# A change to a kernel

A Trainium2 kernel in raw Bass. Each change is traced through the code before it is run; then its result is given, and at the end why.

## The inputs

The reference program's inputs, by name, type and shape:

~~~text
L0_attn_a_hidden_states: float32 [4, 256, 512]
L0_attn_a_w_attn: float32 [512, 1536]
L0_attn_a_b_attn: float32 [1536]
L0_attn_a_w_proj: float32 [512, 512]
L0_attn_a_b_proj: float32 [512]
L0_attn_b_w_gate: float32 [1376, 512]
L0_attn_b_w_up: float32 [1376, 512]
L0_attn_b_w_down: float32 [512, 1376]
L0_ffn_gate_w: float32 [513, 3]
L0_ffn_gate_b: float32 [3]
L0_ffn_w1: float32 [3, 512, 512]
L0_ffn_b1: float32 [3, 512]
L0_ffn_w2: float32 [3, 512, 512]
L0_ffn_b2: float32 [3, 512]
~~~

## The kernel

This version passes the check below. Parts that the changes do not touch are left out, as marked.

~~~python
from contextlib import ExitStack
import numpy as np
import concourse.bass as bass
from concourse import mybir
F32 = mybir.dt.float32
BF16 = mybir.dt.bfloat16
U16 = mybir.dt.uint16
I32 = mybir.dt.int32
ALU = mybir.AluOpType
ACT = mybir.ActivationFunctionType
AX = mybir.AxisListType
P = 128
NEG = -1.0e30
EPS = 1e-5
TERMS = [(0, 0), (0, 1), (1, 0), (1, 1), (0, 2), (2, 0)]
BIAS_PARTS = 4
MAX_PARTS = 3
class Step:
    def __init__(self, var, mul, add):
        self.var, self.mul, self.add = var, mul, add
    def index(self):
        return self.var * self.mul + self.add
class Signal:
    def __init__(self, sem, per, credit=0):
        self.sem, self.per, self.credit = sem, per, credit
        self.waited = Signal.waits
    def count(self, step, k):
        if isinstance(step, Step):
            return step.var * (step.mul * self.per) + (step.add * self.per + k + self.credit)
        return step * self.per + (k + self.credit)
def need(eng, signal, step, k):
    if isinstance(step, int) and signal.count(step, k) <= 0:
        return
    eng.wait_ge(signal.sem, signal.count(step, k))
def need_apart(eng, signal, step, k):
    need(eng, signal, step, k)
    if not isinstance(step, int):
        eng.sem_inc(signal.waited, 1)
def shift(step, n):
    return Step(step.var, step.mul, step.add + n) if isinstance(step, Step) else step + n
class NormSignals:
    def __init__(self, sig, name):
        self.stat = sig(name + "_stat", 2)
        self.rstd = sig(name + "_rstd", 2)
        self.rows = sig(name + "_rows", 1)
class RouteSignals:
    def __init__(self, sig, name, E):
        self.logit = sig(name + "_logit", E, credit=1)
        self.mag = sig(name + "_mag", 1, credit=1)
        self.sums = sig(name + "_sums", 1)
        self.shifted = sig(name + "_shifted", 1)
        self.exp = sig(name + "_exp", 1)
        self.rank = sig(name + "_rank", 1)
        self.spread = sig(name + "_spread", 1)
        self.chain = sig(name + "_chain", 0)
        self.coef = sig(name + "_coef", 1)
class FFNSignals:
    def __init__(self, sig, name, E):
        self.row = sig(name + "_row", 1)
        self.hT_ps = sig(name + "_hT_ps", 1)
        self.hT = sig(name + "_hT", 1)
        self.pre = sig(name + "_pre", 2)
        self.fun = sig(name + "_fun", 6)
        self.mix = sig(name + "_mix", 8)
        self.aT_ps = sig(name + "_aT_ps", 2)
        self.aT = sig(name + "_aT", 2)
        self.y_ps = sig(name + "_y_ps", 1)
        self.y_add = sig(name + "_y_add", 1, credit=1)
        self.b2_add = sig(name + "_b2_add", E)
class MLPSignals:
    def __init__(self, sig, picks, slow):
# ... lines 72 to 80 left out
        self.pick = sig("mlp_pick", picks)
# ... lines 82 to 87 left out
        self.y_add = sig("mlp_y_add", 1, credit=1)
def index(step):
    return step.index() if isinstance(step, Step) else step
def tile_step(b, j, tiles):
    return b * tiles + j if isinstance(b, int) else Step(b, tiles, j)
def alibi_slopes(n):
    base = 2 ** (-2 ** (-(np.log2(n) - 3)))
    return (base ** np.arange(1, n + 1, dtype=np.float32)).astype(np.float32)
def bf16_parts(a, n):
    out = []
    for _ in range(n):
        top = (a.astype(np.float32).view(np.uint32) & 0xFFFF0000).view(np.float32)
        out.append((top.view(np.uint32) >> 16).astype(np.uint16))
        a = a - top.astype(np.float64)
    return out
def alibi_rows(H, S):
    ramp = alibi_slopes(H).astype(np.float64)[:, None] * np.arange(S, dtype=np.float64)[None, :]
    one = np.full((H, S), 0x3F80, np.uint16)
    k_rows, q_rows = [], []
    for kp, qp in zip(bf16_parts(ramp, BIAS_PARTS), bf16_parts(-ramp, BIAS_PARTS)):
        k_rows += [kp, one]
        q_rows += [one, qp]
    k_rows += [one] * MAX_PARTS
    return np.stack(k_rows), np.stack(q_rows)
def build(nc, x_in, w_attn, b_attn, w_proj, b_proj, w_gate, w_up, w_down,
          gate_w, gate_b, w1_in, b1_in, w2_in, b2_in, k_alibi, q_alibi, out, stop=None):
    B, S, D = x_in.shape
    H = k_alibi.shape[1]
    HD = D // H
    KC = D // P
    T = B * S // P
    TB = S // P
    E = w1_in.shape[0]
    I = w_gate.shape[0]
    IC = (I + P - 1) // P
    G = 4
    NG = H // G
    HT = D // P
    H8 = P // HD
    TROWS = len(TERMS) * HD
    SROWS = TROWS + 2 * BIAS_PARTS
    MROWS = SROWS + MAX_PARTS
    SCALE = 1.0 / HD
    KEEP = I - I // 2
    BITS = 31
    PROBES, FIRST_GUESS, STEP, AIM = 4, 0.78, 0.0011, KEEP - 8
    VISION = int(S * 0.3)
    assert TB == 2 and D == 512
    with ExitStack() as ctx:
        def sem(name):
            return ctx.enter_context(nc.semaphore(name))
        def sig(name, per, credit=0):
            return Signal(sem(name), per, credit)
        at = [32 * ((nc.sbuf_base + 31) // 32)]
        def sb(name, shape, dt, offset=None):
            size = {F32: 4, I32: 4, BF16: 2, U16: 2}[dt]
            n = size
            for s in shape[1:]:
                n *= s
            if offset is None:
                offset = at[0]
                at[0] += 32 * ((n + 31) // 32)
                assert at[0] <= nc.sbuf_usable_end, (name, at[0])
            return nc.alloc_sbuf_tensor_at(name, shape, dt, offset=offset)
# ... lines 152 to 162 left out
        NBIAS = 3 * D + D + E * D
# ... lines 164 to 258 left out
        ps = ctx.enter_context(nc.psum_tensor("ps", [P, 8, 512], F32))
# ... lines 260 to 271 left out
        k_out = sig("k_out", TB)
        tr_ps = sig("tr_ps", 4)
        part1 = sig("part1", 4)
        res1 = sig("res1", 4)
# ... lines 276 to 279 left out
        GHALF = NG // 2
# ... lines 281 to 285 left out
        nmT_ok = sig("nmT_ok", 1)
# ... lines 287 to 297 left out
        x_add = sig("x_add", TB, credit=TB)
        norm2, norm3, norm4 = NormSignals(sig, "norm2"), NormSignals(sig, "norm3"), NormSignals(sig, "norm4")
        route1, route2 = RouteSignals(sig, "route1", E), RouteSignals(sig, "route2", E)
        ffn1, ffn2 = FFNSignals(sig, "ffn1", E), FFNSignals(sig, "ffn2", E)
        SLOW = 1 + 4 * BITS + 8
        PICKS = 1 + 3 * (PROBES - 1) + 10
        mlp = MLPSignals(sig, PICKS, SLOW)
# ... lines 305 to 307 left out
        cuts = nc.dram_tensor("cuts", (2, 3, D, S), BF16, kind="Internal").ap()
# ... lines 309 to 317 left out
        ROW_BANK, CHECK_BANK, PROD_BANK, Y_BANK = 6, 7, (6, 7, 6), 7
        block = ctx.enter_context(nc.Block())
        @block.sync
        def _(sp):
# ... lines 322 to 332 left out
            sp.dma_start(wproj[:, :, :], w_proj.rearrange("(c p) n -> p c n", p=P)).then_inc(wproj_in, 16)
            def gather(b, before):
                for side in range(2):
                    need(sp, part3, b, 2 * side + 2)
# ... lines 337 to 339 left out
                for half in range(2):
                    need(sp, sT_ps, before, (half + 1) * GHALF)
                    hs = slice(half * H // 2, (half + 1) * H // 2)
                    for side, stack in enumerate((qst, kst)):
                        for t, term in enumerate(TERMS):
# ... lines 345 to 347 left out
                            ).then_inc(scat[half].sem, 16)
            def maxima(b):
                need(sp, nmT_ok, b, 1)
                for m in range(MAX_PARTS):
                    sp.dma_start(qst[SROWS + m:SROWS + m + 1, :, :],
                                 nmaxT[m * H:(m + 1) * H, :]).then_inc(nm_in.sem, 16)
# ... lines 354 to 400 left out
        def _(pool):
            nc.gpsimd.memset(ident[:, :], 0.0).then_inc(ident_ok, 1)
            nc.gpsimd.memset(neg_half[:, :], -0.5).then_inc(ident_ok, 1)
            pool.wait_ge(ident_ok, 2)
            nc.gpsimd.affine_select(out=ident[:, :], in_=ident[:, :], compare_op=ALU.not_equal, fill=1.0,
                                    base=0, pattern=[[-1, P]], channel_multiplier=1).then_inc(ident_ok, 1)
            nc.gpsimd.memset(ones16[:, :], 1.0).then_inc(ident_ok, 1)
            def constants():
                nc.gpsimd.memset(maskS[:, :], 0.0).then_inc(consts, 1)
                nc.gpsimd.memset(maskT[:, :], 0.0).then_inc(consts, 1)
                nc.gpsimd.memset(vision[:, :], 1.0).then_inc(consts, 1)
                nc.gpsimd.memset(ones32[:, :], 1.0).then_inc(consts, 1)
                nc.gpsimd.memset(first_row[:, :], 1.0).then_inc(consts, 1)
                nc.gpsimd.memset(v_ones[:, :, :, HD:2 * HD], 1.0).then_inc(consts, 1)
                pool.wait_ge(ident_ok, 3)
                nc.gpsimd.tensor_copy(ident16[:, :], ident[:, :]).then_inc(consts, 1)
                pool.wait_ge(consts, 5)
                nc.gpsimd.affine_select(out=maskS[:, :], in_=maskS[:, :], compare_op=ALU.is_ge, fill=NEG,
                                        base=0, pattern=[[-1, P]], channel_multiplier=1).then_inc(consts, 1)
                nc.gpsimd.affine_select(out=maskT[:, :], in_=maskT[:, :], compare_op=ALU.is_ge, fill=NEG,
                                        base=0, pattern=[[1, P]], channel_multiplier=-1).then_inc(consts, 1)
                nc.gpsimd.affine_select(out=vision[:, :], in_=vision[:, :], compare_op=ALU.is_ge, fill=0.0,
                                        base=VISION - 1, pattern=[[0, P]], channel_multiplier=-1).then_inc(consts, 1)
                nc.gpsimd.affine_select(out=first_row[:, :], in_=first_row[:, :], compare_op=ALU.is_ge, fill=0.0,
                                        base=0, pattern=[[0, P]], channel_multiplier=-1).then_inc(consts, 1)
                pool.wait_ge(consts, 10)
                nc.gpsimd.tensor_tensor(text[:, :], ones32[:, :], vision[:, :], ALU.subtract).then_inc(consts, 1)
                for i in range(1 + 2 * 8):
                    nc.gpsimd.memset(numbers[:, i:i + 1], float(i)).then_inc(bits_set, 1)
                for i in range(BITS):
                    nc.gpsimd.memset(bits[:, i:i + 1], 1 << (BITS - 1 - i)).then_inc(bits_set, 1)
            def ln(b):
                need_apart(pool, stat, b, 2 * TB)
                nc.gpsimd.tensor_scalar(spread[:, :], moments[:, :, 1], EPS, None, ALU.add).then_inc(rstd_ok.sem, 1)
                need(pool, rstd_ok, b, 1)
                nc.gpsimd.tensor_tensor(rstd[:, :], spread[:, :], neg_half[:, :], ALU.pow).then_inc(rstd_ok.sem, 1)
            def cut(b):
                for f in range(4):
                    side, pair = f // 2, f % 2
                    need(pool, part2, b, f + 1)
                    r = resid[:, f % 2, :].rearrange("p (h t) -> p h t", h=2)
                    nc.gpsimd.tensor_tensor(parts[:, side, 2, 2 * pair:2 * pair + 2, :], r,
                                            parts[:, side, 1, 2 * pair:2 * pair + 2, :], ALU.subtract
                                            ).then_inc(part3.sem, 1)
            def values(b):
                need(pool, qv_out, b, 2 * TB)
                need_apart(pool, pv_ps, b - 1, NG)
                nc.gpsimd.tensor_copy(v_ones[:, :, :, 0:HD],
                                      v_stage[:, :, :].rearrange("p j (h d) -> p j h d", d=HD)).then_inc(v_copy.sem, 1)
            def norm(signals, step):
                need_apart(pool, signals.stat, step, 2)
                nc.gpsimd.tensor_scalar(ln_spread[:, :], ln_moments[:, 1:2], EPS, None,
                                        ALU.add).then_inc(signals.rstd.sem, 1)
                need(pool, signals.rstd, step, 1)
                nc.gpsimd.tensor_tensor(ln_rstd[:, :], ln_spread[:, :], neg_half[:, 0:1],
                                        ALU.pow).then_inc(signals.rstd.sem, 1)
            ln(0)
            constants()
            cut(0)
            values(0)
            with pool.Fori(0, B - 1) as b:
                ln(b + 1)
                cut(b + 1)
                values(b + 1)
                for j in range(TB):
                    norm(norm2, tile_step(b, j, TB))
            for j in range(TB):
                norm(norm2, tile_step(B - 1, j, TB))
            if stop == 0:
                return
            def take_row(ffn, n, i, before):
                need(pool, before.rows, n, 1)
                need_apart(pool, ffn.hT_ps, shift(n, -2), 1)
                nc.gpsimd.tensor_copy(h_cur[:, i, :], h_all[:, index(n), :]).then_inc(ffn.row.sem, 1)
            def ffn_pool(ffn, before, after):
                for n in range(2):
                    take_row(ffn, n, n, before)
                with pool.Fori(0, T // 2 - 1) as b:
                    for i in range(2):
                        take_row(ffn, Step(b, 2, 2 + i), i, before)
                        if after is not None:
                            norm(after, Step(b, 2, i))
                if after is not None:
                    for n in range(T - 2, T):
                        norm(after, n)
            ffn_pool(ffn1, norm2, norm3)
            if stop == 1:
# ... lines 488 to 500 left out
        def _(act):
# ... lines 502 to 511 left out
            def project(b):
                for j in range(TB):
                    need(act, hT_ps, b, j + 1)
                    nc.scalar.copy(actT[:, :, j * P:(j + 1) * P],
                                   work[j].rearrange("p (c t) -> p c t", c=KC)).then_inc(hT_ok.sem, 1)
                for j in range(TB):
                    need(act, qkv_ps, b, 3 * j + 1)
                    nc.scalar.mul(qk_tok[:, j, 0:D], work[j % 2], SCALE).then_inc(qv_out.sem, 1)
                    need(act, qkv_ps, b, 3 * j + 3)
                    nc.scalar.copy(v_stage[:, j, :], work[j % 2]).then_inc(qv_out.sem, 1)
            def maxima(b):
                need(act, nmT_ps, b, 1)
                nc.scalar.copy(nmaxT[0:MAX_PARTS * H, :],
                               work[0].bitcast(BF16)[0:MAX_PARTS * H, 0:S]).then_inc(nmT_ok.sem, 1)
            def cut(b):
                for f in range(4):
                    side, pair = f // 2, f % 2
                    need(act, tr_ps, b, f + 1)
                    nc.scalar.copy(parts[:, side, 0, 2 * pair:2 * pair + 2, :],
                                   work[f % 2].rearrange("p (h t) -> p h t", h=2)).then_inc(part1.sem, 1)
                    if f >= 1:
                        second_part(b, f - 1)
                second_part(b, 3)
            def second_part(b, f):
                side, pair = f // 2, f % 2
                need(act, res1, b, f + 1)
                nc.scalar.copy(parts[:, side, 1, 2 * pair:2 * pair + 2, :],
                               resid[:, f % 2, :].rearrange("p (h t) -> p h t", h=2)).then_inc(part2.sem, 1)
            def attend(b):
                for g in range(NG):
                    need(act, sT_ps, b, g + 1)
                    if g >= 2:
                        need(act, pv_ps, b, g - 1)
                    nc.scalar.activation(probsT[:, g % 2, :].rearrange("p (k n) -> p k n", k=3), slot[g % 2],
                                         ACT.Exp).then_inc(exp_ok.sem, 1)
                for j in range(TB):
                    need(act, oT_ps, b, j + 1)
                    nc.scalar.copy(actT[:, :, j * P:(j + 1) * P],
                                   work[j].rearrange("p (c t) -> p c t", c=KC)).then_inc(oT_ok.sem, 1)
                for j in range(TB):
                    magnitudes(norm2, route1, tile_step(b, j, TB))
            def magnitudes(norm, route, step):
                need(act, norm.rows, step, 1)
                t = index(step)
                need(act, route.mag, shift(step, -1), 1)
                nc.scalar.activation(abs_junk[:, :], h_all[:, t, :], ACT.Abs,
                                     accum_out=abs_sum[:, bass.ds(t, 1)]).then_inc(route.mag.sem, 1)
            project(0)
            cut(0)
            with act.Fori(0, B - 1) as b:
                project(b + 1)
                maxima(b)
                cut(b + 1)
                attend(b)
            maxima(B - 1)
            attend(B - 1)
            if stop == 0:
                return
            def route_act(route):
                need(act, route.shifted, 0, 1)
                nc.scalar.activation(tiny[:, 10, :], tiny[:, 0, :], ACT.Exp).then_inc(route.exp.sem, 1)
            def functions(ffn, n, i, s):
                need(act, ffn.pre, n, s + 1)
                need(act, ffn.mix, shift(n, -1), 4 * (s + 1))
                x = ps[:, 2 * i + s, :]
                nc.scalar.activation(funs[:, s, 0, :], x, ACT.Tanh).then_inc(ffn.fun.sem, 1)
                nc.scalar.activation(funs[:, s, 1, :], x, ACT.Gelu).then_inc(ffn.fun.sem, 1)
                nc.scalar.activation(funs[:, s, 2, :], x, ACT.Tanh, scale=0.5).then_inc(ffn.fun.sem, 1)
# ... lines 580 to 593 left out
            def ffn_act(ffn):
                ffn_act_step(ffn, 0, 0, False, True, False)
                ffn_act_step(ffn, 1, 1, False, True, True)
                with act.Fori(0, T // 2 - 1) as b:
                    for i in range(2):
                        ffn_act_step(ffn, Step(b, 2, 2 + i), i, True, True, True)
                ffn_act_step(ffn, T, 0, True, False, True)
                ffn_act_step(ffn, T + 1, 1, True, False, False)
# ... lines 602 to 605 left out
            def rows_of(u):
                return min(P, I - u % IC * P)
# ... lines 608 to 616 left out
            def gate_act(n, i):
                need(act, mlp.hT_ps, n, 1)
                nc.scalar.copy(hT[:, i, :, :], ps[:, ROW_BANK, :].rearrange("p (c t) -> p c t", c=KC)
                               ).then_inc(mlp.hT.sem, 1)
            def sizes(n):
                need(act, mlp.gate, n, 1)
                need(act, mlp.prod, shift(n, -1), 3)
                need(act, mlp.slow, shift(n, -1), SLOW)
                nc.scalar.activation(mlp_s[:, :], gate_ps, ACT.Silu).then_inc(mlp.silu.sem, 1)
                need(act, mlp.silu, n, 1)
                nc.scalar.activation(mlp_size[:, :], mlp_s[:, :], ACT.Abs,
                                     accum_out=size_sum[:, :]).then_inc(mlp.size.sem, 1)
# ... lines 629 to 660 left out
        def _(dve):
            def ln(b, first):
                for j in range(TB):
                    x = x_sb[:, b * TB + j, :]
                    nc.vector.bn_stats(stats[:, j, :], x).then_inc(stat.sem, 1)
                need_apart(dve, stat, b, TB)
                for j in range(TB):
                    nc.vector.bn_aggr(moments[:, j, :], stats[:, j, :]).then_inc(stat.sem, 1)
                need(dve, rstd_ok, b, 2)
                for j in range(TB):
                    nc.vector.tensor_scalar(h_sb[:, j, :], x_sb[:, b * TB + j, :], moments[:, j, 0:1],
                                            rstd[:, j:j + 1], ALU.subtract, ALU.mult).then_inc(h_ok.sem, 1)
            def keys(b, j):
                need(dve, qkv_ps, b, 3 * j + 2)
                nc.vector.tensor_copy(qk_tok[:, j, D:2 * D], work[1 - j % 2]).then_inc(k_out.sem, 1)
            def residues(b):
                for f in range(4):
                    side, pair = f // 2, f % 2
                    need(dve, part1, b, f + 1)
                    if f >= 2:
                        need(dve, part3, b, f - 1)
                    r = resid[:, f % 2, :].rearrange("p (h t) -> p h t", h=2)
                    nc.vector.tensor_tensor(r, work[f % 2].rearrange("p (h t) -> p h t", h=2),
                                            parts[:, side, 0, 2 * pair:2 * pair + 2, :],
                                            ALU.subtract).then_inc(res1.sem, 1)
            def maxima(b, between):
                for g in range(NG):
                    need(dve, s_ps, b, g + 1)
                    sl = slot[g % 2]
                    nc.vector.tensor_reduce(nmax[:, 0, g * G:(g + 1) * G],
                                            sl[:, 0, :].rearrange("p (h k) -> p h k", h=G),
                                            AX.X, ALU.max, negate=True).then_inc(max_ok.sem, 1)
                    nc.vector.tensor_reduce(nmax[:, 1, g * G:(g + 1) * G],
                                            sl[:, 1:3, :].rearrange("p s (h k) -> p (s h) k", h=2),
                                            AX.X, ALU.max, negate=True).then_inc(max_ok.sem, 1)
                    between(g)
                need(dve, max_ok, b, 2 * NG)
                nc.vector.tensor_copy(nmax_p[:, :, 0, :], nmax[:, :, :]).then_inc(nm_cut.sem, 1)
                need(dve, nm_cut, b, 1)
                nc.vector.tensor_tensor(nmax_r[:, :, :], nmax[:, :, :], nmax_p[:, :, 0, :],
                                        ALU.subtract).then_inc(nm_cut.sem, 1)
                need(dve, nm_cut, b, 2)
                nc.vector.tensor_copy(nmax_p[:, :, 1, :], nmax_r[:, :, :]).then_inc(nm_cut.sem, 1)
                need(dve, nm_cut, b, 3)
                nc.vector.tensor_tensor(nmax_p[:, :, 2, :], nmax_r[:, :, :], nmax_p[:, :, 1, :],
                                        ALU.subtract).then_inc(nm_cut.sem, 1)
            def attend(b):
                def normalise(g):
                    need(dve, oTr_ps, b, g + 1)
                    o = work[g % 2][:, S:2 * S].rearrange("p (j h e) -> p j h e", j=TB, h=G)
                    nc.vector.reciprocal(rden[:, g % 2, :].rearrange("p (j h) -> p j h", j=TB),
                                         o[:, :, :, HD]).then_inc(rden_ok.sem, 1)
                    need(dve, rden_ok, b, g + 1)
                    r = rden[:, g % 2, :].rearrange("p (j h) -> p j h", j=TB).unsqueeze(3)
                    nc.vector.tensor_tensor(
                        o_tok[:, :, g * G * HD:(g + 1) * G * HD].rearrange("p j (h d) -> p j h d", h=G),
                        o[:, :, :, 0:HD], r.broadcast_to([P, TB, G, HD]), ALU.mult).then_inc(norm_ok.sem, 1)
                for g in range(NG):
                    need(dve, pv_ps, b, g + 1)
                    nc.vector.tensor_copy(outT[:, g % 2, :], work[g % 2][:, 0:S]).then_inc(outT_ok.sem, 1)
                    if g >= 1:
                        normalise(g - 1)
                normalise(NG - 1)
                for j in range(TB):
                    need(dve, y_ps, b, j + 1)
                    x = x_sb[:, b * TB + j, :]
                    nc.vector.tensor_tensor(x, work[j], x, ALU.add).then_inc(x_add.sem, 1)
                for j in range(TB):
                    t = tile_step(b, j, TB)
                    need_apart(dve, x_add, b, j + 1)
                    norm(norm2, t)
                    logit_rows(norm2, route1, t)
            def norm(signals, step):
                x = x_sb[:, index(step), :]
                nc.vector.bn_stats(ln_stats[:, :], x).then_inc(signals.stat.sem, 1)
                need_apart(dve, signals.stat, step, 1)
                nc.vector.bn_aggr(ln_moments[:, :], ln_stats[:, :]).then_inc(signals.stat.sem, 1)
                need(dve, signals.rstd, step, 2)
                nc.vector.tensor_scalar(h_all[:, index(step), :], x, ln_moments[:, 0:1], ln_rstd[:, :],
                                        ALU.subtract, ALU.mult).then_inc(signals.rows.sem, 1)
            def logit_rows(norm, route, step):
                need(dve, norm.rows, step, 1)
                t = index(step)
                for e in range(E):
                    need(dve, route.logit, step, e)
                    nc.vector.scalar_tensor_tensor(out=junk[:, :], in0=h_all[:, t, :], scalar=1.0,
                                                   in1=gate_v[:, 0:D, e], op0=ALU.mult, op1=ALU.mult,
                                                   accum_out=logits[:, t, e:e + 1]).then_inc(route.logit.sem, 1)
            def cut_bias(lo, hi, n):
                r = t = b_raw[0:65, lo:hi]
                nc.vector.tensor_copy(b_p1[0:65, lo:hi], r).then_inc(bias_cut, 1)
                dve.wait_ge(bias_cut, n + 1)
                nc.vector.tensor_tensor(t, r, b_p1[0:65, lo:hi], ALU.subtract).then_inc(bias_cut, 1)
                dve.wait_ge(bias_cut, n + 2)
                nc.vector.tensor_copy(b_p2[0:65, lo:hi], t).then_inc(bias_cut, 1)
                nc.vector.tensor_copy(bias3[0:1, lo:hi], b_p1[0:1, lo:hi]).then_inc(bias_cut, 1)
                dve.wait_ge(bias_cut, n + 3)
                nc.vector.tensor_copy(bias3[32:33, lo:hi], b_p2[32:33, lo:hi]).then_inc(bias_cut, 1)
                nc.vector.tensor_tensor(bias3[64:65, lo:hi], t[64:65], b_p2[64:65, lo:hi],
                                        ALU.subtract).then_inc(bias_cut, 1)
            nc.vector.memset(b_raw[0:65, :], 0.0).then_inc(bias_zero, 1)
            nc.vector.memset(bias3[0:65, :], 0.0).then_inc(bias_zero, 1)
            dve.sem_inc(x_add.sem, TB)
            dve.sem_inc(route1.logit.sem, 1)
            dve.sem_inc(route2.logit.sem, 1)
            dve.wait_ge(x_first, 16)
            ln(0, True)
            dve.wait_ge(bias_in, 48)
            dve.wait_ge(bias_zero, 2)
            cut_bias(B_ATTN, B_ATTN + 3 * D, 0)
            for j in range(TB):
                keys(0, j)
            residues(0)
            dve.wait_ge(bias_in2, 96)
            cut_bias(B_PROJ, NBIAS, 6)
            dve.wait_ge(x_rest, 16)
            dve.wait_ge(gate_in, 48)
            with dve.Fori(0, B - 1) as b:
                ln(b + 1, True)
                maxima(b, lambda g: keys(b + 1, (g - 2) // 3) if g in (2, 5) else None)
                residues(b + 1)
                attend(b)
            maxima(B - 1, lambda g: None)
            attend(B - 1)
            if stop == 0:
                return
            def route_dve(route):
                done = [0]
                def link(ins):
                    done[0] += 1
                    ins.then_inc(route.chain.sem, 1)
                    dve.wait_ge(route.chain.sem, done[0])
                def row(i, n):
                    return tiny[:, i, 0:n]
# ... lines 795 to 873 left out
            def finish(ffn, n, after, route):
                need(dve, ffn.y_ps, n, 1)
                t = index(n)
                x = x_sb[:, t, :]
                nc.vector.tensor_tensor(x, ps[:, 6, :], x, ALU.add).then_inc(ffn.y_add.sem, 1)
                need(dve, ffn.y_add, n, 1)
                for e in range(E):
                    nc.vector.scalar_tensor_tensor(out=x, in0=b2_row[:, e, :], scalar=coef_b2[:, t, e:e + 1], in1=x,
                                                   op0=ALU.mult, op1=ALU.add).then_inc(ffn.b2_add.sem, 1)
                    need_apart(dve, ffn.b2_add, n, e + 1)
                if after is not None:
                    norm(after, n)
            def ffn_dve_step(ffn, n, i, after, back, front, mid):
                if mid:
                    mix(ffn, shift(n, -1), 1 - i, 1)
                if back:
                    finish(ffn, shift(n, -2), after, None)
                if front:
                    mix(ffn, n, i, 0)
            def ffn_dve(ffn, after):
                dve.sem_inc(ffn.y_add.sem, 1)
                ffn_dve_step(ffn, 0, 0, after, False, True, False)
                ffn_dve_step(ffn, 1, 1, after, False, True, True)
                with dve.Fori(0, T // 2 - 1) as b:
                    for i in range(2):
                        ffn_dve_step(ffn, Step(b, 2, 2 + i), i, after, True, True, True)
                ffn_dve_step(ffn, T, 0, after, True, False, True)
                ffn_dve_step(ffn, T + 1, 1, after, True, False, False)
            route_dve(route1)
            ffn_dve(ffn1, norm3)
            if stop == 1:
                return
            def search(n):
                k = [0]
                def link(ins):
                    ins.then_inc(mlp.pick.sem, 1)
                    k[0] += 1
                    need_apart(dve, mlp.pick, n, k[0])
                need_apart(dve, mlp.size, n, 1)
                link(nc.vector.tensor_scalar(guess[:, :], size_sum[:, :], FIRST_GUESS / I, None, ALU.mult))
                for probe in range(PROBES - 1):
                    link(nc.vector.tensor_scalar(mlp_flag[:, :], mlp_size[:, :], guess[:, :], None, ALU.is_ge, ALU.add,
                                                 accum_out=cut_count[:, :]))
                    link(nc.vector.tensor_scalar(guess_step[:, :], cut_count[:, :], STEP, 1.0 - STEP * AIM,
                                                 ALU.mult, ALU.add))
                    link(nc.vector.tensor_tensor(guess[:, :], guess[:, :], guess_step[:, :], ALU.mult))
                link(nc.vector.tensor_scalar(mlp_flag[:, :], mlp_size[:, :], guess[:, :], None, ALU.is_ge, ALU.add,
                                             accum_out=cut_count[:, :]))
                link(nc.vector.tensor_scalar(short[:, :], cut_count[:, :], -1.0, float(KEEP), ALU.mult, ALU.add))
                link(nc.vector.tensor_copy(ladder[:, 0:1], guess[:, :]))
                need_apart(dve, mlp.prodT_ps, shift(n, -1), 3)
                link(nc.vector.scalar_tensor_tensor(out=mlp_prod[:, :], in0=mlp_size[:, :], scalar=guess[:, :],
                                                    in1=mlp_size[:, :], op0=ALU.is_lt, op1=ALU.mult))
                link(nc.vector.max(ladder[:, 1:9], mlp_prod[:, :]))
                link(nc.vector.scalar_tensor_tensor(out=mlp_prod[:, :], in0=mlp_prod[:, :], scalar=ladder[:, 8:9],
                                                    in1=mlp_prod[:, :], op0=ALU.is_lt, op1=ALU.mult))
                link(nc.vector.max(ladder[:, 9:17], mlp_prod[:, :]))
                link(nc.vector.scalar_tensor_tensor(out=pickout[:, :], in0=numbers[:, :], scalar=short[:, :],
                                                    in1=ladder[:, :], op0=ALU.is_equal, op1=ALU.mult,
                                                    accum_out=threshold[:, :]))
                link(nc.vector.tensor_scalar(mlp_flag[:, :], mlp_size[:, :], threshold[:, :], None, ALU.is_ge, ALU.add,
                                             accum_out=cut_count[:, :]))
                link(nc.vector.tensor_scalar(failed[:, :], cut_count[:, :], float(KEEP), None, ALU.not_equal))
                assert k[0] == PICKS, (k[0], PICKS)
            def product(n):
                need(dve, mlp.up, n, 1)
                nc.vector.tensor_tensor(mlp_prod[:, :], mlp_s[:, :], up_ps, ALU.mult).then_inc(mlp.prod.sem, 1)
                need(dve, mlp.prod, n, 1)
                nc.vector.tensor_tensor(mlp_prod[:, :], mlp_prod[:, :], mlp_flag[:, :], ALU.mult
                                        ).then_inc(mlp.prod.sem, 1)
                need_apart(dve, mlp.check, n, 1)
                nc.vector.tensor_copy(failures[0:1, :], check_ps).then_inc(mlp.prod.sem, 1)
                need_apart(dve, mlp.prod, n, 3)
                some = dve.value_load(failures[0:1, 0:1], min_val=0, max_val=P)
                with dve.If(some > 0):
# ... lines 949 to 951 left out
            def search_bits(n):
                nc.vector.memset(cut_at[:, :], 0).then_inc(mlp.slow.sem, 1)
                with dve.Fori(0, BITS) as bit:
                    def after(k):
                        dve.wait_ge(mlp.slow.sem, mlp.slow.count(n, 1) + (bit * 4 + k))
                    after(0)
                    nc.vector.tensor_tensor(cut_try[:, :], cut_at[:, :], bits[:, bass.ds(bit, 1)],
# ... lines 959 to 970 left out
                def link(ins):
                    ins.then_inc(mlp.slow.sem, 1)
                    k[0] += 1
                    if k[0] < SLOW:
                        need(dve, mlp.slow, n, k[0])
# ... lines 976 to 990 left out
            def mlp_finish(n, i):
                need(dve, mlp.y_ps, n, 1)
                x = x_sb[:, index(n), :]
                nc.vector.tensor_tensor(x, ps[:, Y_BANK, :], x, ALU.add).then_inc(mlp.y_add.sem, 1)
                need_apart(dve, mlp.y_add, n, 1)
                norm(norm4, n)
                logit_rows(norm4, route2, n)
            dve.sem_inc(mlp.y_add.sem, 1)
            dve.wait_ge(bits_set, BITS + 17)
            def mlp_dve_step(n, i, back):
                search(n)
                if back:
                    mlp_finish(shift(n, -1), 1 - i)
                product(n)
# ... lines 1005 to 1015 left out
        def _(pe):
            def biased(out_ap, at_col, first):
                return nc.tensor.matmul(out_ap, ones16[0:65, :], bias3[0:65, at_col:at_col + D], start=first, stop=False)
            def turn_rows(b):
                need(pe, h_ok, b, TB)
                for j in range(TB):
                    need(pe, x_add, b - 2, j + 1)
                    for c in range(KC):
                        m = nc.tensor.transpose(work[j][:, c * P:(c + 1) * P],
                                                h_sb[:, j, c * P:(c + 1) * P], ident[:, :])
                    m.then_inc(hT_ps.sem, 1)
            def project_part(b, j, n, wait_bias=None):
                w = work[(3 * j + n) % 2]
                if j == 0 and n == 0:
                    need(pe, hT_ok, b, 1)
                elif j == 0 and n == 1:
                    need(pe, hT_ok, b, 2)
                elif (j, n) in ((0, 2), (1, 1), (1, 2)):
                    need(pe, qv_out, b, {(0, 2): 1, (1, 1): 2, (1, 2): 3}[(j, n)])
                else:
                    need(pe, k_out, b, 1)
                for c in range(KC):
                    nc.tensor.matmul(w, actT[:, c, j * P:(j + 1) * P], wqkv[:, c, n * D:(n + 1) * D],
                                     start=(c == 0), stop=False)
                if wait_bias:
                    wait_bias()
                nc.tensor.matmul(w, ones16[0:65, :], bias3[0:65, B_ATTN + n * D:B_ATTN + (n + 1) * D],
                                 start=False, stop=True).then_inc(qkv_ps.sem, 1)
            def project(b, wait_bias):
                for j in range(TB):
                    for n in range(3):
                        project_part(b, j, n, wait_bias if (j, n) == (0, 0) else None)
            def turn(b, before):
                for f in range(4):
                    side, pair = f // 2, f % 2
                    if f == 0:
                        need(pe, qv_out, b, 3)
                        need(pe, k_out, b, 2)
                        need(pe, nmT_ok, before, 1)
                    elif f == 1:
                        need(pe, qv_out, b, 4)
                    else:
                        need(pe, res1, b, f - 1)
                    for i in range(2):
                        for j in range(TB):
                            m = nc.tensor.transpose(
                                work[f % 2][:, i * S + j * P:i * S + (j + 1) * P],
                                qk_tok[:, j, side * D + (2 * pair + i) * P:side * D + (2 * pair + i + 1) * P],
                                ident[:, :])
                    m.then_inc(tr_ps.sem, 1)
            def masked(bank, mask, cols):
                return nc.tensor.matmul(cols, ident16[:, :], mask, start=True, stop=False, skip_group_check=True)
            def diagonal(mask, n):
                return mask[:, :].unsqueeze(1).broadcast_to([P, n, P])
            def scores(b, between):
                for g in range(NG):
                    if g % GHALF == 0:
                        need(pe, scat[g // GHALF], b, scat[g // GHALF].per)
                    sl = slot[g % 2]
                    if g >= 2:
                        need(pe, max_ok, b, 2 * (g - 1))
                    nc.tensor.matmul(sl[:, 0, :].rearrange("p (h k) -> p h k", h=G), ident16[:, :], diagonal(maskS, G),
                                     start=True, stop=False, skip_group_check=True)
                    for s in range(2):
                        nc.tensor.matmul(sl[:, 1 + s, :].rearrange("p (h k) -> p h k", h=2)[:, :, P:S], ident16[:, :],
                                         diagonal(maskS, 2), start=True, stop=False, skip_group_check=True)
                    for i in range(G):
                        h = g * G + i
                        nc.tensor.matmul(sl[:, 0, i * P:(i + 1) * P], qst[0:SROWS, h, 0:P],
                                         kst[0:SROWS, h, 0:P], start=False, stop=True, skip_group_check=True)
                        m = nc.tensor.matmul(sl[:, 1 + i // 2, (i % 2) * S:(i % 2 + 1) * S],
                                             qst[0:SROWS, h, P:S], kst[0:SROWS, h, :],
                                             start=False, stop=True, skip_group_check=True)
                    m.then_inc(s_ps.sem, 1)
                    between(g)
            def maxima(b, wait_bank):
                need(pe, nm_cut, b, 4)
                wait_bank()
                for j in range(TB):
                    m = nc.tensor.transpose(work[0].bitcast(BF16)[0:MAX_PARTS * H, j * P:(j + 1) * P],
                                            nmax_p[:, j, :, :].rearrange("p m h -> p (m h)"), ident16[:, :])
                m.then_inc(nmT_ps.sem, 1)
# ... lines 1098 to 1128 left out
            def back(b, g):
                need(pe, outT_ok, b, g + 1)
                for j in range(TB):
                    m = nc.tensor.transpose(work[g % 2][:, S + j * P:S + (j + 1) * P],
                                            outT[:, g % 2, j * P:(j + 1) * P], ident[:, :])
                m.then_inc(oTr_ps.sem, 1)
            def attend(b, last):
                need(pe, nm_in, b, nm_in.per)
                need(pe, v_copy, b, 1)
                for g in range(NG + 2):
                    if g < NG:
                        scores_t(b, g)
                    if 1 <= g <= NG:
                        n = g - 1
                        if n >= 2:
                            need(pe, norm_ok, b, n - 1)
                        elif last:
                            need(pe, x_add, b - 1, TB)
                        else:
                            need(pe, res1, b + 1, 4)
                        weigh(b, n)
                    if g >= 2:
                        back(b, g - 2)
                need(pe, norm_ok, b, NG)
                for j in range(TB):
                    for c in range(KC):
                        m = nc.tensor.transpose(work[j][:, c * P:(c + 1) * P], o_tok[:, j, c * P:(c + 1) * P],
                                                ident[:, :])
                    m.then_inc(oT_ps.sem, 1)
                for j in range(TB):
                    need(pe, oT_ok, b, j + 1)
                    for c in range(KC):
                        nc.tensor.matmul(work[j], actT[:, c, j * P:(j + 1) * P], wproj[:, c, :],
                                         start=(c == 0), stop=False)
                    nc.tensor.matmul(work[j], ones16[0:65, :], bias3[0:65, B_PROJ:B_PROJ + D],
                                     start=False, stop=True).then_inc(y_ps.sem, 1)
            pe.wait_ge(ident_ok, 4)
            turn_rows(0)
            pe.wait_ge(wqkv_in, 16 * KC)
            project(0, lambda: pe.wait_ge(bias_cut, 6))
            pe.wait_ge(consts, 11)
            turn(0, -1)
            pe.wait_ge(alibi_in, 32)
            pe.wait_ge(wproj_in, 16)
            pe.wait_ge(bias_cut, 12)
            with pe.Fori(0, B - 1) as b:
                def between(g):
                    if g == 0:
                        turn_rows(b + 1)
                    elif g <= 3 * TB:
                        project_part(b + 1, (g - 1) // 3, (g - 1) % 3)
                scores(b, between)
                maxima(b, lambda: need(pe, k_out, b + 1, 2))
                turn(b + 1, b)
                attend(b, False)
            scores(B - 1, lambda g: None)
            maxima(B - 1, lambda: need(pe, x_add, B - 2, 1))
            attend(B - 1, True)
            if stop == 0:
                return
            def route_pe(route):
                need(pe, route.mag, T - 1, 1)
                first, second = abs_sum[:, 0:T:2], abs_sum[:, 1:T:2]
                nc.tensor.matmul(ps[:, 7, 0:B], vision[:, :], first, start=True, stop=True, skip_group_check=True)
                nc.tensor.matmul(ps[:, 7, B:2 * B], text[:, :], first, start=True, stop=False, skip_group_check=True)
                nc.tensor.matmul(ps[:, 7, B:2 * B], ones32[:, :], second, start=False, stop=True,
                                 skip_group_check=True).then_inc(route.sums.sem, 1)
                need(pe, route.rank, 0, 1)
                nc.tensor.matmul(ps[:, 7, 0:2 * E * B], first_row[:, :], tiny[:, 20, :].bitcast(BF16)[:, 0:2 * E * B],
                                 start=True, stop=True).then_inc(route.spread.sem, 1)
# ... lines 1199 to 1233 left out
            def expert_of(n):
                if isinstance(n, Step):
                    b = n.var + n.add // 2
                    return bass.ds(b, 1)
                return slice(n // 2, n // 2 + 1)
            def ffn_pe(ffn, route):
                need(pe, route.coef, 0, 1)
                ffn_pe_step(ffn, 0, 0, False, True)
                ffn_pe_step(ffn, 1, 1, False, True)
                with pe.Fori(0, T // 2 - 1) as b:
                    for i in range(2):
                        ffn_pe_step(ffn, Step(b, 2, 2 + i), i, True, True)
                ffn_pe_step(ffn, T, 0, True, False)
                ffn_pe_step(ffn, T + 1, 1, True, False)
# ... lines 1248 to 1269 left out
            def wide(first_bank, n_hT, w, signal):
                for q in range(0, I, D):
                    m = min(D, I - q)
                    for c in range(KC):
                        last = nc.tensor.matmul(ps[:, first_bank + q // D, 0:m], hT[:, n_hT, c, :], w[:, c, q:q + m],
                                                start=(c == 0), stop=(c == KC - 1))
                last.then_inc(signal.sem, 1)
            def mlp_turn_row(n, i):
                need(pe, mlp.row, n, 1)
                for c in range(KC):
                    last = nc.tensor.transpose(ps[:, ROW_BANK, c * P:(c + 1) * P],
                                               h_cur[:, i, c * P:(c + 1) * P], ident[:, :])
                last.then_inc(mlp.hT_ps.sem, 1)
            def mlp_gate(n, i):
                need(pe, mlp.hT, n, 1)
                need(pe, mlp.silu, shift(n, -1), 1)
                wide(0, i, wgT, mlp.gate)
# ... lines 1287 to 1339 left out
_INS = ["L0_attn_a_hidden_states", "L0_attn_a_w_attn", "L0_attn_a_b_attn", "L0_attn_a_w_proj", "L0_attn_a_b_proj",
        "L0_attn_b_w_gate", "L0_attn_b_w_up", "L0_attn_b_w_down", "L0_ffn_gate_w", "L0_ffn_gate_b",
        "L0_ffn_w1", "L0_ffn_b1", "L0_ffn_w2", "L0_ffn_b2"]
def kernel(**inputs):
# ... lines 1344 to 1347 left out
    B, S, D = arrays["in_" + _INS[0]].shape
    arrays["k_alibi"], arrays["q_alibi"] = alibi_rows(32, S)
    args = [nc.dram_tensor(n, a.shape, mybir.dt.from_np(a.dtype), kind="ExternalInput").ap()
            for n, a in arrays.items()]
    out = nc.dram_tensor("out", (B, S, D), F32, kind="ExternalOutput").ap()
# ... lines 1353 to 1356 left out
~~~

## The check

Each version is built for the chip and then run in the instruction-level simulator with its race detector on. The run must end, and the outputs must be finite and agree with the reference within bounds. A version can fail by a data race, a semaphore race, a deadlock, NaN or inf, wrong values, a read of memory that it has not written, or a refusal by the build. The simulator fills memory that was never written with NaN and refuses most reads of bytes that still belong to an earlier tile.

## Change 1, to the kernel above

~~~diff
--- before.py
+++ after.py
@@ -458,14 +458,18 @@
             constants()
             cut(0)
             values(0)
-            with pool.Fori(0, B - 1) as b:
-                ln(b + 1)
-                cut(b + 1)
-                values(b + 1)
+            ln(1)
+            cut(1)
+            values(1)
+            with pool.Fori(0, B - 2) as b:
+                ln(b + 2)
+                cut(b + 2)
                 for j in range(TB):
                     norm(norm2, tile_step(b, j, TB))
-            for j in range(TB):
-                norm(norm2, tile_step(B - 1, j, TB))
+                values(b + 2)
+            for b in (B - 2, B - 1):
+                for j in range(TB):
+                    norm(norm2, tile_step(b, j, TB))
             if stop == 0:
                 return
             def take_row(ffn, n, i, before):
@@ -523,15 +527,16 @@
                 need(act, nmT_ps, b, 1)
                 nc.scalar.copy(nmaxT[0:MAX_PARTS * H, :],
                                work[0].bitcast(BF16)[0:MAX_PARTS * H, 0:S]).then_inc(nmT_ok.sem, 1)
-            def cut(b):
-                for f in range(4):
+            def cut(b, fs):
+                for f in fs:
                     side, pair = f // 2, f % 2
                     need(act, tr_ps, b, f + 1)
                     nc.scalar.copy(parts[:, side, 0, 2 * pair:2 * pair + 2, :],
                                    work[f % 2].rearrange("p (h t) -> p h t", h=2)).then_inc(part1.sem, 1)
                     if f >= 1:
                         second_part(b, f - 1)
-                second_part(b, 3)
+                if 3 in fs:
+                    second_part(b, 3)
             def second_part(b, f):
                 side, pair = f // 2, f % 2
                 need(act, res1, b, f + 1)
@@ -548,8 +553,6 @@
                     need(act, oT_ps, b, j + 1)
                     nc.scalar.copy(actT[:, :, j * P:(j + 1) * P],
                                    work[j].rearrange("p (c t) -> p c t", c=KC)).then_inc(oT_ok.sem, 1)
-                for j in range(TB):
-                    magnitudes(norm2, route1, tile_step(b, j, TB))
             def magnitudes(norm, route, step):
                 need(act, norm.rows, step, 1)
                 t = index(step)
@@ -557,14 +560,19 @@
                 nc.scalar.activation(abs_junk[:, :], h_all[:, t, :], ACT.Abs,
                                      accum_out=abs_sum[:, bass.ds(t, 1)]).then_inc(route.mag.sem, 1)
             project(0)
-            cut(0)
+            cut(0, range(4))
             with act.Fori(0, B - 1) as b:
                 project(b + 1)
+                cut(b + 1, (0, 1))
                 maxima(b)
-                cut(b + 1)
+                cut(b + 1, (2, 3))
                 attend(b)
             maxima(B - 1)
+            for t in range(T - 2 * TB):
+                magnitudes(norm2, route1, t)
             attend(B - 1)
+            for t in range(T - 2 * TB, T):
+                magnitudes(norm2, route1, t)
             if stop == 0:
                 return
             def route_act(route):
@@ -704,7 +712,11 @@
                 need(dve, nm_cut, b, 3)
                 nc.vector.tensor_tensor(nmax_p[:, :, 2, :], nmax_r[:, :, :], nmax_p[:, :, 1, :],
                                         ALU.subtract).then_inc(nm_cut.sem, 1)
-            def attend(b):
+            def second_norm(b, j):
+                t = tile_step(b, j, TB)
+                norm(norm2, t)
+                logit_rows(norm2, route1, t)
+            def attend(b, tail):
                 def normalise(g):
                     need(dve, oTr_ps, b, g + 1)
                     o = work[g % 2][:, S:2 * S].rearrange("p (j h e) -> p j h e", j=TB, h=G)
@@ -720,16 +732,13 @@
                     nc.vector.tensor_copy(outT[:, g % 2, :], work[g % 2][:, 0:S]).then_inc(outT_ok.sem, 1)
                     if g >= 1:
                         normalise(g - 1)
+                    if tail and g in (2, 5):
+                        second_norm(b - 1, g // 3)
                 normalise(NG - 1)
                 for j in range(TB):
                     need(dve, y_ps, b, j + 1)
                     x = x_sb[:, b * TB + j, :]
                     nc.vector.tensor_tensor(x, work[j], x, ALU.add).then_inc(x_add.sem, 1)
-                for j in range(TB):
-                    t = tile_step(b, j, TB)
-                    need_apart(dve, x_add, b, j + 1)
-                    norm(norm2, t)
-                    logit_rows(norm2, route1, t)
             def norm(signals, step):
                 x = x_sb[:, index(step), :]
                 nc.vector.bn_stats(ln_stats[:, :], x).then_inc(signals.stat.sem, 1)
@@ -775,13 +784,19 @@
             cut_bias(B_PROJ, NBIAS, 6)
             dve.wait_ge(x_rest, 16)
             dve.wait_ge(gate_in, 48)
-            with dve.Fori(0, B - 1) as b:
+            def step(b, tail):
                 ln(b + 1, True)
                 maxima(b, lambda g: keys(b + 1, (g - 2) // 3) if g in (2, 5) else None)
                 residues(b + 1)
-                attend(b)
+                attend(b, tail)
+            step(0, False)
+            with dve.Fori(0, B - 2) as b:
+                step(b + 1, True)
             maxima(B - 1, lambda g: None)
-            attend(B - 1)
+            attend(B - 1, True)
+            for j in range(TB):
+                dve.wait_ge(x_add.sem, x_add.count(B - 1, TB))
+                second_norm(B - 1, j)
             if stop == 0:
                 return
             def route_dve(route):
@@ -908,7 +923,7 @@
                 def link(ins):
                     ins.then_inc(mlp.pick.sem, 1)
                     k[0] += 1
-                    need_apart(dve, mlp.pick, n, k[0])
+                    need(dve, mlp.pick, n, k[0])
                 need_apart(dve, mlp.size, n, 1)
                 link(nc.vector.tensor_scalar(guess[:, :], size_sum[:, :], FIRST_GUESS / I, None, ALU.mult))
                 for probe in range(PROBES - 1):
@@ -924,9 +939,11 @@
                 need_apart(dve, mlp.prodT_ps, shift(n, -1), 3)
                 link(nc.vector.scalar_tensor_tensor(out=mlp_prod[:, :], in0=mlp_size[:, :], scalar=guess[:, :],
                                                     in1=mlp_size[:, :], op0=ALU.is_lt, op1=ALU.mult))
+                need_apart(dve, mlp.pick, n, k[0])
                 link(nc.vector.max(ladder[:, 1:9], mlp_prod[:, :]))
                 link(nc.vector.scalar_tensor_tensor(out=mlp_prod[:, :], in0=mlp_prod[:, :], scalar=ladder[:, 8:9],
                                                     in1=mlp_prod[:, :], op0=ALU.is_lt, op1=ALU.mult))
+                need_apart(dve, mlp.pick, n, k[0])
                 link(nc.vector.max(ladder[:, 9:17], mlp_prod[:, :]))
                 link(nc.vector.scalar_tensor_tensor(out=pickout[:, :], in0=numbers[:, :], scalar=short[:, :],
                                                     in1=ladder[:, :], op0=ALU.is_equal, op1=ALU.mult,
@@ -1045,15 +1062,17 @@
                 for j in range(TB):
                     for n in range(3):
                         project_part(b, j, n, wait_bias if (j, n) == (0, 0) else None)
-            def turn(b, before):
-                for f in range(4):
+            def turn(b, before, fs):
+                for f in fs:
                     side, pair = f // 2, f % 2
                     if f == 0:
                         need(pe, qv_out, b, 3)
                         need(pe, k_out, b, 2)
-                        need(pe, nmT_ok, before, 1)
                     elif f == 1:
                         need(pe, qv_out, b, 4)
+                    elif f == 2:
+                        need(pe, res1, b, 1)
+                        need(pe, nmT_ok, before, 1)
                     else:
                         need(pe, res1, b, f - 1)
                     for i in range(2):
@@ -1167,7 +1186,7 @@
             pe.wait_ge(wqkv_in, 16 * KC)
             project(0, lambda: pe.wait_ge(bias_cut, 6))
             pe.wait_ge(consts, 11)
-            turn(0, -1)
+            turn(0, -1, range(4))
             pe.wait_ge(alibi_in, 32)
             pe.wait_ge(wproj_in, 16)
             pe.wait_ge(bias_cut, 12)
@@ -1178,8 +1197,9 @@
                     elif g <= 3 * TB:
                         project_part(b + 1, (g - 1) // 3, (g - 1) % 3)
                 scores(b, between)
-                maxima(b, lambda: need(pe, k_out, b + 1, 2))
-                turn(b + 1, b)
+                turn(b + 1, b, (0, 1))
+                maxima(b, lambda: need(pe, res1, b + 1, 1))
+                turn(b + 1, b, (2, 3))
                 attend(b, False)
             scores(B - 1, lambda g: None)
             maxima(B - 1, lambda: need(pe, x_add, B - 2, 1))
~~~

### Trace

1. The hunks in order.
   - Pool driver: `ln(1)`, `cut(1)`, `values(1)` are peeled. The loop has B-2 trips, with `norm` for batch b ahead of `values(b + 2)`. The last two batches are normalised after it. Touches v_ones, v_stage, ln_spread, ln_rstd.
   - Activation `cut(b, fs)`: the four turns can be split.
   - Activation `attend`: `magnitudes` leaves it.
   - Activation driver: turns 0 and 1 come before `maxima(b)`, 2 and 3 after. `magnitudes` runs around the last `attend`, on abs_junk, abs_sum and route1.mag.
   - Vector `second_norm`, and `attend(b, tail)` calling it for batch b-1 at g = 2 and 5. The x_add wait goes.
   - Vector driver: `step(0, False)` is peeled, B-2 trips follow, and the tail waits on x_add.
   - `search`: `need_apart` becomes `need`, with apart waits kept before the two `max` calls.
   - Tensor `turn(b, before, fs)`: the nmT_ok wait moves from f=0 to f=2.
   - Tensor driver: turns 0,1, then `maxima` with a res1 wait, then turns 2,3. Touches work[0] and work[1].

2. Pool counts. Batch order is ln 0,1,2..B-1, with the same order for cut and values. Norm covers 0..B-3 in the loop, then B-2 and B-1. Vector order is `second_norm(0)` inside attend(1), up to `second_norm(B-2)` inside attend(B-1), then B-1 after it. The tile steps run 0..T-1 on both sides, so stat and rstd (2 per tile) line up.

3. Can Vector stall in attend(b) at g=2 against Pool? It needs `signals.rstd` of batch b-1. Pool reaches that after `ln(b+1)`, `cut(b+1)` and the earlier `values(b)`. `ln(b+1)` needs stat, issued at the start of the Vector step. `cut(b+1)` needs part2, made by Activation before its attend(b). `values(b)` needs `pv_ps` of b-1, already past. For b=B-1 Pool stands after `values(B-1)`, which needs pv_ps(B-2). No cycle appears. `values(b+1)` now follows norm(b-1) and waits for pv_ps(b, NG). Vector has norm's results by then and the attend continues.

4. Does v_stage lose its protection? Activation writes `v_stage[:, j, :]` for b+1 during scores(b), before Tensor waits on v_copy(b) in attend(b). Formerly magnitudes(b-1) also tied Activation to Pool's norm, which came after values(b). The Activation end of that tie is gone. The remaining chain: the write needs `qkv_ps` for b+1, which needs turn_rows(b+1), hence `need(pe, h_ok, b, TB)`. h_ok(b+1) needs rstd_ok(b+1, 2) from Pool `ln(b+1)`. In the new Pool order values(b) precedes ln(b+1): values(0) then ln(1), values(1) then ln(2), and values(b+2) ends a trip before ln(b+3). Each Q7 core serves its own partitions and moves on only after its share (Trainium skill, GPSIMD Engine Reference), so ln's completion on all cores follows the copy's reads. The write is ordered.

5. x_sb read after its own engine's write. The skill's VectorE page says a same-engine read-after-write needs a semaphore, and `need_apart(dve, x_add, b, j + 1)` is gone. Is there another path? In attend(b) at g=2 Vector has passed pv_ps(b, 3). Before that, Tensor passed turn_rows(b+1) in scores(b), with `need(pe, x_add, b - 2, j + 1)`. At argument b+1 this is x_add(b-1, 1) and (b-1, 2): values 2b+1 and 2b+2. For b=1 these are 3 and 4: two credits plus two adds. For b=B-1 no turn_rows runs, but `elif last: need(pe, x_add, b - 1, TB)` precedes weigh 0, so pv_ps(B-1, 1) carries x_add(B-2, 2). The tail waits for x_add.count(B-1, 2) = 2(B-1)+2+2 = 2B+2, exactly the total. The chain holds in all three places.

6. work[0] in the Tensor reorder. Turn f=0 of b+1 writes work[0]. The last projection there is (j=1, n=1), the key, read with k_out(b+1, 2), which f=0 waits for. f=1 writes work[1], last read by the value copy, qv_out 4, also waited. Then nmT goes to work[0]: `need(pe, res1, b + 1, 1)` follows Vector's read of turn 0, which itself waited part1(b+1, 1), Activation's read. Turn f=2 overwrites nmT after `need(pe, nmT_ok, before, 1)`. f=3 waits res1 2. For `turn(0, -1, range(4))` the nmT_ok count is -1+1 = 0, so `need` returns.

7. Does that order hang? Vector: maxima(b) needs only s_ps(b, all), finished before turn 0. It then gives nm_cut 4 and residue 0 once part1 is 1. Activation: part1 1, part1 2, `second_part(b, 0)` on res1 1, then nmT_ps. Tensor has nm_cut 4 and res1 1, so nmT_ps comes. Then nmT_ok, turn 2, part1 3, `second_part` 1 on res1 2, which needed part1 2 only. Residue 2 needs part3 1, from part2 1. Residue 3 and part3 2 follow likewise. It runs through.

8. Bank sharing between readers. While Activation copies nmT from work[0], Vector can only be in residue 1 on work[1], since residue 2 waits part1 3. Activation's f=2 copy on work[0] beside residue 1 on work[1] is two banks. No collision.

9. parts reuse, now that turn 0 no longer waits nmT_ok. Activation overwrites `parts[:, 0, 0, ...]` for b+1 after tr_ps. Tensor has passed both `scat` waits in scores(b), and the scatters follow the parts reads of gather(b). The DMA lines to `cuts` are partly left out; the printed scat wait closes the rest. nmax_p is rewritten only after s_ps(b+1), behind the Tensor transposes. nmaxT is rewritten after nmT_ps(b+1), behind `need(pe, nm_in, b, nm_in.per)`.

10. Magnitudes. For t < T-2TB = 2(B-2), rows up to batch B-3 come from Vector attend(B-2), which does not need Activation's attend(B-1). The rest wait for rows made in and after attend(B-1). Mag waits are t-1+1+1 = t+1, starting at 1 from the credit; its increment is not printed, but the old first wait had the same value. Where abs_junk and junk lie is left out, so an overlap with an attention buffer cannot be tested.

11. Second-phase entry. route_pe waits mag(T-1), hence rows(T-1), hence all x_add, so bank 7 is free. Pool's `take_row` follows norm(T-1), whose stat follows attend(B-1). Neither starts earlier than before.

12. `search`. Every link still waits for mlp.pick at k[0]; only the extra `sem_inc` is dropped. Is any result read without a wait? None. Does an instruction now carry a register-valued wait it cannot hold? `need` directly before `scalar_tensor_tensor` with accum_out stands in logit_rows, and before `tensor_scalar` with pointer scalars in `ln`. `max` keeps its apart wait, whose k[0] equals the previous link's count. `tensor_scalar` with accum_out has no printed precedent, and the Trainium skill does not say. In `second_norm` at g=2, bn_stats follows normalise's tensor_tensor with no wait in front; at the tail the wait is an integer.

13. Expressions: `attend(b + 1)` makes tile_step(b+1-1, j, 2), index (b+1-1)*2+j, running from 0 to 2(B-3)+1 in the loop. In bounds, and the same kind of arithmetic as turn_rows(b+1) with b-2.

14. Weighing. No printed fault. The riskiest new access is bn_stats reading x_sb of batch b-1 without its own wait. It is closed by `need(pe, x_add, b - 2, j + 1)` in turn_rows and by `need(pe, x_add, b - 1, TB)` at the end, seen through pv_ps. What remains is the unseen placement of junk buffers and the plain wait before accumulating tensor_scalar. The forecast is a pass.

Verdict before the run: it passes the check (chance of passing: 82 in 100).

### Result

The version passed the check.

## Why change 1 passed

A near version deadlocked:

~~~text
DeadlockException: Deadlock detected!
simulate(): machine quiescent with 5 timeline(s) still parked — deadlock:
  Core 0: DVE waits for PL, PL waits for PE, PE waits for DVE.
  The program has branches, so an instruction said to be still to come may never run.
  Core 0: DVE is stuck at I-1577 (RegisterAlu, just before kernel.py:746): norm2_rstd (Sem148) is 0 and must be >= 2. PL I-437 (TensorScalarPtr, kernel.py:452) would add 1, but comes 4 instructions after I-429, where PL is stuck; 11 more instructions would add to it.
[cut]
~~~

From that version to this one:

~~~diff
--- before.py
+++ after.py
@@ -465,7 +465,7 @@
                 ln(b + 2)
                 cut(b + 2)
+                for j in range(TB):
+                    norm(norm2, tile_step(b, j, TB))
                 values(b + 2)
-                for j in range(TB):
-                    norm(norm2, tile_step(b, j, TB))
             for b in (B - 2, B - 1):
                 for j in range(TB):
@@ -569,6 +569,8 @@
                 attend(b)
             maxima(B - 1)
+            for t in range(T - 2 * TB):
+                magnitudes(norm2, route1, t)
             attend(B - 1)
-            for t in range(T):
+            for t in range(T - 2 * TB, T):
                 magnitudes(norm2, route1, t)
             if stop == 0:
~~~

It could most easily have broken in the Pool loop. `attend(b, tail)` on Vector now runs `second_norm(b - 1, g // 3)` in the middle of the groups, so Vector needs `norm2_rstd` from Pool before it can finish batch b.

`values(b + 2)` contains `need_apart(pool, pv_ps, b - 1, NG)`, which here means all NG = 8 groups of batch b+1. Those groups need Vector's `outT_ok` and `norm_ok`. The `norm(norm2, tile_step(b, j, TB))` line placed before `values(b + 2)` supplies the statistic first.

The near version had the two the other way round. In its first trip Pool waits in `values(2)` for all of batch 1, while Vector stands at g = 2 of `attend(1)` wanting `norm2_rstd` >= 2 at value 0. Tensor likely stops before weigh 4, whose `need(pe, norm_ok, b, n - 1)` wants 3 when Vector has given 2. That is the message's ring: DVE waits for PL, PL for PE, PE for DVE. I-437 is the `norm` add; I-429, where PL is stuck, is likely the wait in `values`. The rule comes from the code and the message: a queue cannot pass a blocked wait to reach the increment its waiter needs.

On a chip. No chip run of this version is shown, and a pass in the simulator leaves that open.

The trace in hindsight. The forecast was right. Step 3 decided it: "`values(b+1)` now follows norm(b-1) and waits for pv_ps(b, NG)" is exactly the order the near version lacks, though step 14 ranked another access as riskiest.

Step 7 is false in "maxima(b) needs only s_ps(b, all)": its `between` also runs `keys`, waiting for `qkv_ps` of b+1 at counts 2 and 5 of that batch. Those projections are issued inside `scores(b, between)`, before turn 0, so the conclusion stands.

Steps 9 and 10 leaned on left-out lines (the transfers to `cuts`, the junk buffers, the mag credit), and step 12 left open the plain wait before an accumulating `tensor_scalar`. The pass settles these for the simulator only.

To carry over. When one engine's work for an earlier batch is moved into the middle of its current batch, check that the engine supplying that work issues it before any wait for the current batch's completion.
